# A change to a kernel

A Trainium2 kernel in raw Bass. Each change is traced through the code before it is run; then its result is given, and at the end why.

## The inputs

From the reference program:

~~~python
kernel_name = 'mk_decoder_postln_d1_seqx_r4_4b40fe'
~~~

The reference program's inputs, by name, type and shape:

~~~text
x: float32 [4, 1024, 256]
ctx_1024: float32 [4, 64, 256]
L0_attn_Wq: float32 [256, 256]
L0_attn_bq: float32 [256]
L0_attn_Wk: float32 [256, 256]
L0_attn_bk: float32 [256]
L0_attn_Wv: float32 [256, 256]
L0_attn_bv: float32 [256]
L0_attn_Wo: float32 [256, 256]
L0_attn_bo: float32 [256]
L0_xattn_Wq: float32 [256, 256]
L0_xattn_bq: float32 [256]
L0_xattn_Wkv: float32 [512, 256]
L0_xattn_bkv: float32 [512]
L0_xattn_Wo: float32 [256, 256]
L0_xattn_bo: float32 [256]
L0_ffn_ln1_w: float32 [256]
L0_ffn_ln1_b: float32 [256]
L0_ffn_w_qkv: float32 [256, 768]
L0_ffn_w_proj: float32 [256, 256]
L0_ffn_ln2_w: float32 [256]
L0_ffn_ln2_b: float32 [256]
L0_ffn_gate_w: float32 [256, 8]
L0_ffn_gate_b: float32 [8]
L0_ffn_w1: float32 [8, 256, 1024]
L0_ffn_w2: float32 [8, 1024, 256]
~~~

## The kernel

This version passes the check below. Parts that the changes do not touch are left out, as marked.

~~~python
from contextlib import ExitStack
import numpy as np
import concourse.bass as bass
from concourse import mybir
F32 = mybir.dt.float32
BF16 = mybir.dt.bfloat16
I32 = mybir.dt.int32
U32 = mybir.dt.uint32
ALU = mybir.AluOpType
ACT = mybir.ActivationFunctionType
AX = mybir.AxisListType
ds = bass.ds
B, S, D, H = 4, 1024, 256, 16
# ... lines 14 to 16 left out
NT = B * TPB
# ... lines 18 to 30 left out
def project_and_attend(nc, ctx, t, dram):
    def sb(name, shape, dt=F32):
        return ctx.enter_context(nc.sbuf_tensor("sb_m_" + name, shape, dt))
    def sem(name):
        return ctx.enter_context(nc.semaphore("m_" + name))
# ... lines 36 to 39 left out
    ps, pz, ident, v_all, y_all = t["ps"], t["pz"], t["ident"], t["v_all"], t["y_all"]
# ... lines 41 to 93 left out
    with nc.Block() as block:
# ... lines 95 to 180 left out
        def _(pe):
            pe.wait_ge(w_in, 48)
            def turn_tiles(b):
                if b > 0:
                    pe.wait_ge(xs_done, b)
                for n in range(TPB):
                    for k in range(KT):
                        tr = pe.transpose(ps[2 * (n // 4) + k][:, n % 4 * P:(n % 4 + 1) * P],
                                          xs[:, n, k * P:(k + 1) * P], ident[:, :])
# ... lines 190 to 203 left out
            def values(b, i):
# ... lines 205 to 209 left out
                bank = ps[(4, 5, 6, 5)[i // 2] if last else 4 + i // 2]
                for k in range(KT):
                    mm = pe.matmul(bank[:, i % 2 * D:(i % 2 + 1) * D], xT[b % 2][:, k, i * P:(i + 1) * P],
# ... lines 213 to 224 left out
            def slot(s, par, it, edge):
# ... lines 226 to 285 left out
                def maxima():
# ... lines 287 to 293 left out
                    pe.matmul(maxima_bank(s)[0:TPB, 0:P], mx[:, (par - 1) % 2, :],
                              ident[:, :], start=True, stop=True).then_inc(mxT_done, 1)
                def results():
# ... lines 297 to 303 left out
                    for r in range(2):
                        for c in range(0, P, 32):
                            tr = pe.matmul(ps[rotating("yT")][c:c + 32, r * P:(r + 1) * P],
                                           y_raw[:, r * P + c:r * P + c + 32], ident[:, :], start=True, stop=True,
# ... lines 308 to 337 left out
        def _(act):
# ... lines 339 to 352 left out
            def take_values(b, bank, first, banks):
                act.activation(v_all[:, b * H:(b + 1) * H, first:first + 2 * banks, :],
                               pz[:, bank:bank + banks, :].rearrange("p q (r h d) -> p h (q r) d", r=2, h=H),
# ... lines 356 to 476 left out
def autocorrelation(nc, ctx, t, dram):
    def sb(name, shape, dt=F32):
        return ctx.enter_context(nc.sbuf_tensor("sb_" + name, shape, dt))
    def sem(name):
        return ctx.enter_context(nc.semaphore(name))
    X, ps, pz = t["X"], t["ps"], t["pz"]
# ... lines 483 to 557 left out
    BANKS = (6, 7, 4, 5)
    SEQ = (2, 3, 6, 7, 0, 4, 1, 5)
    CHUNKS = ((2, 4, 4), (0, 1, 6), (1, 2, 8))
    with nc.Block() as block:
        @block.sync
        def _(sp):
# ... lines 564 to 585 left out
            sp.dma_start(t["ident"][:, :], dram["ident"]).then_inc(t["common_in"], 16)
# ... lines 587 to 599 left out
            sp.wait_ge(t["common_in"], 17)
        @block.gpsimd
        def _(pool):
            pool.memset(t["neg_half"][:, :], -0.5).then_inc(t["common_in"], 1)
# ... lines 604 to 614 left out
        def _(pe):
# ... lines 616 to 640 left out
            def batch(b, last):
# ... lines 642 to 649 left out
                for i, f in enumerate(SEQ):
                    r, q = f // 4, f % 4
                    bank = ps[BANKS[i % 4]]
# ... lines 653 to 656 left out
                    for k in range(KT):
                        mm = pe.matmul(bank[:, :], xfT[:, k, r, q * P:(q + 1) * P], w_qk[:, k, :],
                                       start=(k == 0), stop=(k == KT - 1 and f != 3))
                    if f == 3:
                        mm = pe.matmul(bank[:, :], f0[:, :], b_qk[:, :], start=False, stop=True)
# ... lines 662 to 680 left out
                    pe.matmul(even[:, 0:P - 1], cross[:, 7, cs], inv_even[:, 1, 0:P - 1], start=True, stop=True)
                    pe.matmul(even[:, P - 1:256], cross[:, 3, cs], inv_even[:, 0, :], start=True, stop=False)
                    pe.matmul(even[:, P - 1:256], cross[0:1, 7, cs], inv_even[0:1, 4, :], start=False, stop=True)
                    for h in range(2):
                        mm = pe.matmul(even[:, 256 + h * P:256 + (h + 1) * P], cross[:, 2 + 4 * h, cs], inv_even[:, 2 + h, 0:P],
                                       start=True, stop=True)
                    mm.then_inc(inv_even_done, 1)
                pe.wait_ge(cross_done, 3 * b + 3)
                for c in range(KT):
                    cs = slice(c * P, (c + 1) * P)
                    pe.wait_ge(qk_copied, 8 * b + 7 + c)
                    for r in range(2):
                        for k in range(2):
                            mm = pe.matmul(ps[BANKS[2 + c]][:, r * 256:(r + 1) * 256], cross[:, 4 * r + k, cs],
                                           inv_odd[:, 2 * r + k, :], start=(k == 0), stop=(k == 1))
                    mm.then_inc(inv_odd_done, 1)
            pe.wait_ge(fwd_in, 32)
            turn_back(0)
            forward(0)
            pe.wait_ge(qk_in, 64)
            for b in range(B):
                batch(b, b == B - 1)
            pe.wait_ge(kv_in, 96)
            pe.wait_ge(vwo_copied, B)
            for c in range(KT):
                for k in range(KT):
                    mm = pe.matmul(ps[c][:, 0:B * C], w_kv[:, k, c * P:(c + 1) * P], ctxT[:, k, :],
                                   start=(k == 0), stop=(k == KT - 1))
                mm.then_inc(v_done, 1)
            pe.wait_ge(zeroed, 3)
            for n, b in enumerate((2, 3, 0, 1)):
                if n >= 2:
                    pe.wait_ge(v_copied, KT + n - 1)
                def of_half(row, half):
                    return row.rearrange("p (j q d) -> p j q d", q=2, d=DK)[:, :, half, :]
                for k in range(KT):
                    for half in range(2):
                        pe.matmul(ps[b][C * half:C * half + C, 0:P], ctxT[:, k, b * C:(b + 1) * C],
                                  of_half(w_kv[:, k, D:2 * D], half), start=(k == 0), stop=False)
                for half in range(2):
                    mm = pe.matmul(ps[b][C * half:C * half + C, 0:P], ones_row[:, :], of_half(bias_v[:, :], half),
                                   start=False, stop=True)
                mm.then_inc(v_done, 1)
# ... lines 724 to 729 stand in the diff
            with pe.If(general > 0):
                pe.wait_ge(gen_weights, G)
                for b in range(B):
                    for i in range(1, TPB):
                        n = b * (TPB - 1) + i - 1
                        if n >= 4:
                            pe.wait_ge(gen_added, n - 3)
                        for k in range(KT):
                            mm = pe.matmul(ps[n % 4][:, 0:D], w_sort[:, b * KT + k, i * P:(i + 1) * P],
                                           vwo[:, b * KT + k, :], start=(k == 0), stop=(k == KT - 1))
                        mm.then_inc(gen_y, 1)
                pe.nop()
            pe.wait_ge(weights, 1)
            for b in range(B):
                for k in range(KT):
                    mm = pe.matmul(ps[4 + b][:, 0:D], w_sort[:, b * KT + k, 0:P], vwo[:, b * KT + k, :],
                                   start=(k == 0), stop=(k == KT - 1))
                mm.then_inc(y_done, 1)
        @block.scalar
        def _(act):
            def turned(b):
                for c in range(KT):
                    act.wait_ge(spectrum, 4 * b + 2 * c + 1)
                    act.activation(xfT[:, c, :, 0:256], ps[c][:, :].rearrange("p (r n) -> p r n", r=2),
                                   ACT.Identity).then_inc(spectrum_T, 1)
                    act.wait_ge(spectrum, 4 * b + 2 * c + 2)
                    for h in range(2):
                        act.activation(xfT[:, c, :, 256 + h * P:256 + (h + 1) * P],
                                       ps[2 + c][:, h * 256:(h + 1) * 256].rearrange("p (r n) -> p r n", r=2),
                                       ACT.Identity).then_inc(spectrum_T, 1)
            def batch(b, last):
                need(act, cross_done, 3 * b)
                if last:
                    act.wait_ge(v_in, 80)
                    for c in range(KT):
                        act.wait_ge(v_done, c + 1)
                        act.activation(vT[:, c, :], ps[c][:, 0:B * DK], ACT.Identity, bias=b_v[:, c:c + 1]).then_inc(v_copied, 1)
                for i, f in enumerate(SEQ):
                    act.wait_ge(qk_done, 8 * b + i + 1)
                    act.activation(qk[:, f, :], ps[BANKS[i % 4]][:, :], ACT.Identity).then_inc(qk_copied, 1)
                if not last:
                    turned(b + 1)
                else:
# ... lines 773 to 915 left out
            dve.tensor_scalar(tail[:, 1:2], tail[:, 0:1], EXP_ZERO, None, ALU.is_ge).then_inc(tail_done, 1)
            dve.wait_ge(tail_counted, 1)
            dve.tensor_copy(tail_flag[:, :], ps[7][0:1, 0:1]).then_inc(tail_done, 1)
            dve.wait_ge(exps, 1)
            ch.link(dve.tensor_reduce(wsum[:, :], e8[:, :, :], AX.X, ALU.add))
            ch.link(dve.reciprocal(wrec[:, :], wsum[:, :]))
            dve.wait_ge(zeroed, 2)
            ch.link(dve.tensor_tensor(w_sort[:, :, 0:TOP], e8[:, :, :],
                                      wrec[:, :].unsqueeze(2).broadcast_to([P, G, TOP]), ALU.mult))
            dve.wait_ge(tail_done, 3)
            dve.wait_ge(bo_added, B)
            general = dve.value_load(tail_flag[0:1, 0:1], min_val=0, max_val=P)
            with dve.If(general > 0):
                gs = Chain(dve, sort_steps)
                gs.link(dve.tensor_scalar(neg_m[:, :], m8[:, :, 0], -1.0, None, ALU.mult))
                STEPS = S // TOP
                for g in range(G):
                    with dve.Fori(0, STEPS) as i:
                        st = Chain(dve, sort_steps, 1 + g * STEPS * 2 + i * 2)
                        st.link(dve.max(cur8[:, :], corr[:, g, :]))
                        dve.tensor_copy(w_sort[:, g, ds(i * TOP, TOP)], cur8[:, :])
                        st.link(dve.match_replace(corr[:, g, :], cur8[:, :], corr[:, g, :], LOWEST))
                    dve.sem_inc(sorted_done, 1)
                for g in range(G):
                    dve.wait_ge(gen_exps, g + 1)
                    gs2 = Chain(dve, sort_steps, 1 + G * STEPS * 2 + g)
                    gs2.link(dve.reciprocal(wrec[:, g:g + 1], wsum[:, g:g + 1]))
                    dve.tensor_scalar(w_sort[:, g, :], w_sort[:, g, :], wrec[:, g:g + 1], None,
                                      ALU.mult).then_inc(gen_weights, 1)
                for b in range(B):
                    for i in range(1, TPB):
                        n = b * (TPB - 1) + i - 1
                        dve.wait_ge(gen_y, n + 1)
                        dve.tensor_tensor(X[:, b * TPB + i, :], X[:, b * TPB + i, :], ps[n % 4][:, 0:D],
                                          ALU.add).then_inc(gen_added, 1)
                dve.wait_ge(gen_added, B * (TPB - 1))
                dve.nop()
            dve.sem_inc(weights, 1)
            for b in range(B):
                dve.wait_ge(y_done, b + 1)
                dve.tensor_tensor(X[:, b * TPB, :], X[:, b * TPB, :], ps[4 + b][:, 0:D], ALU.add)
    with nc.Block() as block:
        @block.gpsimd
# ... lines 959 to 964 stand in the diff
    row_stats(dve, ch, tiles, stats, spare, count)
    moments(dve, ch, stats, mv, spare, count)
def row_stats(dve, ch, tiles, stats, spare, count):
    alone(dve, spare)
    for n in range(count):
        last = dve.bn_stats(stats[:, n, :], tiles[:, n, :])
    ch.link(last)
def moments(dve, ch, stats, mv, spare, count):
    alone(dve, spare)
    for n in range(count):
        last = dve.bn_aggr(mv[:, n, :], stats[:, n, :])
    ch.link(last)
    ch.link(dve.tensor_scalar(mv[:, :, 1], mv[:, :, 1], EPS, None, ALU.add))
def cross_attention(nc, ctx, t, dram):
    def sb(name, shape, dt=F32):
        return ctx.enter_context(nc.sbuf_tensor("sb_b_" + name, shape, dt))
    def sem(name):
        return ctx.enter_context(nc.semaphore("b_" + name))
    X, ps, pz, ident, neg_half = t["X"], t["ps"], t["pz"], t["ident"], t["neg_half"]
    w_q, w_o, bias_q, bias_o = t["cross_wq"], t["cross_wo"], t["cross_bq"], t["cross_bo"]
    C = dram["ctxT"].shape[1] // B
    HP = H // 2
    kblk = t["kblk_mem"][:, :, :].rearrange("p (c b) n -> p c b n", c=KT)
    vblk = t["vblk_mem"][:, :, 0:HP * 2 * DK].rearrange("p b (j w) -> p b j w", w=2 * DK)
    GT = 4
    NG = NT // GT
    assert TPB == 2 * GT and HP == 8 and KT == 2
    stats = sb("stats", [P, GT, 6])
    mv = sb("mv", [P, 2, GT, 2])
    rstd = sb("rstd", [P, 2, GT])
    shift = sb("shift", [P, 2, GT])
    stats_c = sb("stats_c", [P, GT, 6])
    mv_c = sb("mv_c", [P, GT, 2])
    rstd_c = sb("rstd_c", [P, GT])
    shift_c = sb("shift_c", [P, GT])
    ones_pair = sb("ones_pair", [P, 2 * DK])
    xs = sb("xs", [P, 2, GT, D])
    xT = sb("xT", [P, KT, 2, 2 * P])
    qT = sb("qT", [P, KT, 2, GT * P])
    mx = sb("mx", [P, 2, H])
    pr = sb("pr", [P, 2, H, C])
    prT = sb("prT", [P, 2, HP, P])
    rec = sb("rec", [P, D])
# ... lines 1008 to 1039 left out
    with nc.Block() as block:
# ... lines 1041 to 1045 left out
        def _(pool):
# ... lines 1047 to 1070 left out
            for n in range(SLOTS):
                g, r = n // GT, n % GT
                if r == 0 and g + 2 < NG:
                    power(g + 2)
                if g + 2 < NG:
# ... lines 1076 to 1081 left out
        def _(pe):
            def piece(p, bank):
                kind, m = p
                if kind == "turn":
                    pe.wait_ge(xs_done, 2 * m + 2)
                    for k in range(KT):
                        for n in range(2):
                            mm = pe.transpose(bank[:, (2 * k + n) * P:(2 * k + n + 1) * P],
                                              xs[:, m // 2 % 2, m % 2 * 2 + n, k * P:(k + 1) * P], ident[:, :])
                else:
                    part = int(kind == "query1")
                    pe.wait_ge(piece_copied, NUMBER["turn", m] + 1)
                    for k in range(KT):
                        mm = pe.matmul(bank[:, 0:2 * P], w_q[:, k, part * P:(part + 1) * P], xT[:, k, m % 2, :],
                                       start=(k == 0), stop=(k == KT - 1))
                mm.then_inc(piece_done, 1)
            def score(n):
                g, r, b = n // GT, n % GT, n // TPB
                if r % 2 == 0:
                    pe.wait_ge(piece_copied, NUMBER["query1", n // 2] + 1)
                need(pe, shifted, n - 1)
                for c in range(KT):
                    for half in range(2):
                        rows = slice(64 * half, 64 * half + 64)
                        mm = pe.matmul(ps[2 * (n % 2) + half][:, c * 256:(c + 1) * 256], qT[rows, c, g % 2, r * P:(r + 1) * P],
                                       kblk[rows, c, b, :], start=True, stop=True, skip_group_check=True)
                mm.then_inc(scores, 1)
            def turn_weights(n):
                pe.wait_ge(probs, n + 1)
                need(pe, probsT_copied, n)
                for j in range(HP):
                    tr = pe.transpose(ps[4 + j // 4][:, j % 4 * P:(j % 4 + 1) * P],
                                      pr[:, n % 2, 2 * j:2 * j + 2, :].rearrange("p h c -> p (h c)"), ident[:, :])
                tr.then_inc(probsT, 1)
            def products(n):
                pe.wait_ge(probsT_copied, n + 1)
                need(pe, yT_done, n)
                for sums in range(2):
                    for j in range(HP):
                        jj = pair(j)
                        at = 2 * DK * (jj % 4)
                        mm = pe.matmul(ps[6][at:at + 2 * DK, sums * D + jj // 4 * P:sums * D + (jj // 4 + 1) * P],
                                       (vblk[:, n // TPB, jj, :], ones_pair[:, :])[sums], prT[:, n % 2, j, :],
                                       start=True, stop=True, skip_group_check=True)
                mm.then_inc(pv, 1)
            def project(n, bank_used_by):
                pe.wait_ge(yT_done, n + 1)
                if bank_used_by:
                    pe.wait_ge(piece_copied, NUMBER[bank_used_by[-1]] + 1)
                need(pe, out_copied, n)
# ... lines 1132 to 1137 stand in the diff
                piece(p, ps[4 + NUMBER[p] % 4])
            pe.wait_ge(ones_set, 3)
            for n in range(SLOTS):
                if n < NT:
                    score(n)
                turns, queries = pieces_of(n)
                for p in turns:
# ... lines 1145 to 1150 stand in the diff
                    need(pe, out_copied, n - 2)
                    pe.wait_ge(piece_copied, NUMBER[p])
                    piece(p, ps[7])
                if 0 <= n - 1 < NT:
                    products(n - 1)
                if 0 <= n - 2 < NT:
                    project(n - 2, turns + queries)
        @block.scalar
        def _(act):
            def norm(m):
                G, r = m // GT, m % GT
                if r == 0:
                    act.wait_ge(shift_done, G + 1)
                if G >= 2:
                    act.wait_ge(piece_done, NUMBER["turn", (m - 2 * GT) // 2] + 1)
                    act.wait_ge(bo_added, m - 2 * GT + 1)
                act.activation(xs[:, G % 2, r, :], X[:, m, :], ACT.Identity, bias=shift[:, G % 2, r:r + 1],
                               scale=rstd[:, G % 2, r:r + 1]).then_inc(xs_done, 1)
            def take(p, bank):
                kind, m = p
                act.wait_ge(piece_done, NUMBER[p] + 1)
                if kind == "turn":
                    act.activation(xT[:, :, m % 2, :], bank[:, :].rearrange("p (k n) -> p k n", k=KT),
                                   ACT.Identity).then_inc(piece_copied, 1)
                else:
                    part = int(kind == "query1")
                    act.activation(qT[:, part, m // 2 % 2, m % 2 * 2 * P:(m % 2 + 1) * 2 * P], bank[:, 0:2 * P], ACT.Identity,
                                   bias=bias_q[:, part:part + 1]).then_inc(piece_copied, 1)
            def close(c):
                part, own = c % 2, c // 2
                act.wait_ge(close_shift, c + 1)
                for r in range(GT):
                    m = part * GT + r
                    act.activation((X, t["xs_c"])[own][:, m, :], X[:, m, :], ACT.Identity, bias=shift_c[:, r:r + 1],
                                   scale=rstd_c[:, r:r + 1]).then_inc(x_done, 1)
            for m in range(GT):
                norm(m)
            for p in EARLY:
                take(p, ps[4 + NUMBER[p] % 4])
            for m in range(GT, 2 * GT):
                norm(m)
            for n in range(SLOTS):
                g, r = n // GT, n % GT
# ... lines 1194 to 1207 left out
                if g + 2 < NG:
# ... lines 1209 to 1216 left out
        def _(dve):
# ... lines 1218 to 1259 left out
            for n in range(SLOTS):
# ... lines 1261 to 1263 left out
                if r == 0 and g + 2 < NG:
# ... lines 1265 to 1273 left out
                if g + 3 < NG:
# ... lines 1275 to 1280 left out
def project_qkv(nc, ctx, t, dram):
    def sb(name, shape, dt=F32):
        return ctx.enter_context(nc.sbuf_tensor("sb_c_" + name, shape, dt))
    def sem(name):
        return ctx.enter_context(nc.semaphore("c_" + name))
    X, ps, pz, ident, neg_half, v_all = t["X"], t["ps"], t["pz"], t["ident"], t["neg_half"], t["v_all"]
# ... lines 1287 to 1302 left out
    with nc.Block() as block:
# ... lines 1304 to 1337 left out
        def _(pe):
            pe.wait_ge(w_in, 48)
            with pe.Fori(0, B) as b:
                pe.wait_ge(xs_done, 2 * b + 1)
                for n in range(TPB):
                    for k in range(KT):
                        tr = pe.transpose(ps[2 * (n // 4) + k][:, n % 4 * P:(n % 4 + 1) * P],
                                          xs[:, n, k * P:(k + 1) * P], ident[:, :])
# ... lines 1346 to 1425 left out
def self_attention(nc, ctx, t, dram):
    def sb(name, shape, dt=F32):
        return ctx.enter_context(nc.sbuf_tensor("sb_m_" + name, shape, dt))
    def sem(name):
        return ctx.enter_context(nc.semaphore("m_" + name))
    ps, pz, ident, v_all, y_all = t["ps"], t["pz"], t["ident"], t["v_all"], t["y_all"]
# ... lines 1432 to 1465 left out
    with nc.Block() as block:
# ... lines 1467 to 1517 left out
        def _(pe):
            pe.wait_ge(set_up, 3)
            def slot(s, par, it, edge):
# ... lines 1521 to 1578 left out
                def maxima():
# ... lines 1580 to 1584 left out
                    pe.matmul(ps[rotating("mxT")][0:TPB, 0:P], mx[:, (par - 1) % 2, :],
                              ident[:, :], start=True, stop=True).then_inc(mxT_done, 1)
                def results():
# ... lines 1588 to 1594 left out
                    for r in range(2):
                        for c in range(0, P, 32):
                            tr = pe.matmul(ps[rotating("yT")][c:c + 32, r * P:(r + 1) * P],
                                           y_raw[:, r * P + c:r * P + c + 32], ident[:, :], start=True, stop=True,
# ... lines 1599 to 1670 left out
def gate(nc, ctx, t, dram):
    def sb(name, shape, dt=F32):
        return ctx.enter_context(nc.sbuf_tensor("sb_g_" + name, shape, dt))
    def sem(name):
        return ctx.enter_context(nc.semaphore("g_" + name))
    X, ps, pz, ident, neg_half, y_all, logits = (t[n] for n in (
        "X", "ps", "pz", "ident", "neg_half", "y_all", "logits"))
    E = dram["gate_w"].shape[1]
    GT = 4
    NG = NT // GT
    assert TPB == 2 * GT and E == NG
# ... lines 1682 to 1707 left out
    with nc.Block() as block:
        @block.sync
        def _(sp):
# ... lines 1711 to 1714 left out
            for g in range(NG):
# ... lines 1716 to 1719 left out
                sp.wait_ge(zs_done, g + 1)
                sp.dma_start(z_rows, zs[:, g % 2, :, :]).then_inc(z_stored[g % 2], 16)
                sp.dma_start(t["w2"][:, g, :, :], dram["w2"][g].rearrange("(k p) n -> p k n", p=P)).then_inc(t["w2_in"], 16)
            for q in z_stored:
                sp.wait_ge(q, 16 * NG // 2)
            sp.wait_ge(stored, 16 * NG)
        @block.gpsimd
        def _(pool):
            for g in range(NG):
                need(pool, zs_done, g - 1)
                pool.wait_ge(var_done, g + 1)
                pool.tensor_tensor(rstd[:, g % 2, :], mv[:, g % 2, :, 1], neg_half[:, 0:GT], ALU.pow).then_inc(rstd_done, 1)
        @block.tensor
        def _(pe):
            def turn(g):
                pe.wait_ge(ys_done, g + 1)
                need(pe, yT_copied, g)
                for n in range(GT):
                    for k in range(KT):
                        tr = pe.transpose(ps[k][:, n * P:(n + 1) * P], ys[:, g % 2, n, k * P:(k + 1) * P], ident[:, :])
                tr.then_inc(yT_done, 1)
            def project(g):
                pe.wait_ge(yT_copied, g + 1)
                for n in range(GT):
                    if n % 2 == 0:
                        need(pe, res_done, 2 * g - 1 + n // 2 if g else 0)
                    for k in range(KT):
                        mm = pe.matmul(ps[2 + n // 2][:, n % 2 * D:(n % 2 + 1) * D], yT[:, g % 2, k, n * P:(n + 1) * P],
                                       w[:, k, :], start=(k == 0), stop=(k == KT - 1))
                    if n % 2 == 1:
                        mm.then_inc(out_done, 1)
            def turn_normed(g):
                pe.wait_ge(zs_done, g + 1)
                need(pe, zT_copied, 2 * g)
                for n in range(GT):
                    for k in range(KT):
                        tr = pe.transpose(ps[4 + k][:, n * P:(n + 1) * P], zs[:, g % 2, n, k * P:(k + 1) * P], ident[:, :])
                tr.then_inc(zT_done, 1)
            def score(g):
                pe.wait_ge(zT_copied, 2 * g + 2)
                need(pe, logits_copied, g)
                for n in range(GT):
                    for k in range(KT):
# ... lines 1763 to 1777 stand in the diff
        def _(act):
            def gather(g):
                need(act, yT_done, g - 1)
                act.activation(ys[:, g % 2, :, :].rearrange("p n (h d) -> p h n d", h=H),
                               y_all[:, g // 2 * H:(g // 2 + 1) * H, g % 2 * GT:(g % 2 + 1) * GT, :],
                               ACT.Identity).then_inc(ys_done, 1)
            def take(g):
                act.wait_ge(yT_done, g + 1)
                need(act, out_done, 2 * g - 2)
                act.activation(yT[:, g % 2, :, :], pz[:, 0:2, :], ACT.Identity).then_inc(yT_copied, 1)
            gather(0)
            gather(1)
            take(0)
            act.wait_ge(w_in, 16 * len(loads))
            for g in range(NG + 2):
                if g + 1 < NG:
                    take(g + 1)
                if 0 <= g - 1 < NG:
                    need(act, logits_done, g - 2)
                    act.wait_ge(zT_done, g)
                    for k in range(KT):
                        act.activation(zT[:, (g - 1) % 2, k, :], ps[4 + k][:, :], ACT.Identity,
                                       bias=ln_b[:, k:k + 1], scale=ln_w[:, k:k + 1]).then_inc(zT_copied, 1)
                if g + 2 < NG:
                    gather(g + 2)
        @block.vector
        def _(dve):
            def residual(g, j):
                rows = X[:, g * GT + 2 * j:g * GT + 2 * j + 2, :]
                out = ps[2 + j][:, :].rearrange("p (r d) -> p r d", r=2)
                dve.wait_ge(out_done, 2 * g + j + 1)
                dve.tensor_tensor(x3[:, g % 2, 2 * j:2 * j + 2, :], rows, out, ALU.add).then_inc(x3_done, 1)
                dve.scalar_tensor_tensor(out=rows, in0=rows, scalar=2.0, in1=out,
                                         op0=ALU.mult, op1=ALU.add).then_inc(res_done, 1)
            def statistics(g):
                dve.wait_ge(x3_done, 2 * g + 2)
                layer_stats(dve, Chain(dve, dve_steps, 3 * g), x3[:, g % 2, :, :], stats, mv[:, g % 2, :, :], spare, GT)
                dve.sem_inc(var_done, 1)
            def norm(g):
                need(dve, z_stored[g % 2], 16 * (g // 2))
                need(dve, zT_done, g - 1)
                dve.wait_ge(rstd_done, g + 1)
                for n in range(GT):
# ... lines 1821 to 1824 left out
            for g in range(NG + 2):
                if g < NG:
                    residual(g, 0)
                if 0 <= g - 1 < NG:
                    norm(g - 1)
                if g < NG:
# ... lines 1831 to 1836 left out
def route(nc, ctx, t, dram):
    def sb(name, shape, dt=F32):
        return ctx.enter_context(nc.sbuf_tensor("sb_r_" + name, shape, dt))
    def sem(name):
        return ctx.enter_context(nc.semaphore("r_" + name))
    ps, ident, logits, owner, token_from, token_to = (t[n] for n in (
        "ps", "ident", "logits", "owner", "token_from", "token_to"))
    E = dram["gate_w"].shape[1]
    J = dram["slot"].shape[1]
    before, prefer, count, token, slot_no = (t["tables"][n] for n in ("before", "prefer", "count", "token", "slot"))
# ... lines 1847 to 1857 left out
    place = sb("place", [P, E, NT])
    total_i = sb("total_i", [P, E], I32)
    blocks_i = sb("blocks_i", [P, E], I32)
    blocks = sb("blocks", [P, E])
    blocks_until = sb("blocks_until", [P, E])
    base = sb("base", [P, E])
    reached = sb("reached", [P, E])
    owner_col = sb("owner_col", [P, 1])
    row = sb("row", [P, NT])
    row_i = sb("row_i", [P, NT], I32)
    in_block_i = sb("in_block_i", [P, NT], I32)
    in_block = sb("in_block", [P, NT], BF16)
    block_at = sb("block_at", [P, NT], BF16)
    left = sb("left", [P, NT])
    left_i = sb("left_i", [P, NT], I32)
    part_i = sb("part_i", [P, 2, NT], I32)
    part = sb("part", [P, 2, NT], BF16)
    own_slot = sb("own_slot", [P, J])
    places = sb("places", [P, P, CH], BF16)
    block_starts = sb("block_starts", [P, J, NT], BF16)
    at_block = sb("at_block", [P, J, NT], BF16)
    left_at = sb("left_at", [P, 2, J, NT], BF16)
    at_place = sb("at_place", [P, P, NT], BF16)
    low = sb("low", [P, J])
    found = sb("found", [P, J])
    spare_slot = sb("spare_slot", [P, J])
    moved = sb("moved", [P, J])
    ones_set, tables_made, owner_done, hot_done, counted, steps, at_done, found_done = (sem(n) for n in (
        "ones_set", "tables_made", "owner_done", "hot_done", "counted", "steps", "at_done", "found_done"))
    assert B * S + J * P < 1 << 16 and J <= P and B * S <= 256 * 256
    with nc.Block() as block:
        @block.sync
        def _(sp):
            sp.wait_ge(owner_done, 2)
            for j in range(len(w1_in) - 1):
                e = sp.value_load(owner[0:1, j:j + 1], min_val=0, max_val=E - 1)
                sp.dma_start(w1[:, j, :, :], dram["w1"][ds(e, 1), :, :].rearrange("o (k p) n -> p (o k) n", p=P)).then_inc(w1_in[j], 16)
        @block.gpsimd
        def _(pool):
            pool.memset(every[:, :], 1.0).then_inc(ones_set, 1)
            pool.memset(going_on[:, :, :], 1.0).then_inc(ones_set, 1)
            pool.wait_ge(ones_set, 2)
            pool.memset(going_on[:, :, 0:1], 0.0).then_inc(ones_set, 1)
            pool.wait_ge(tables_in, TABLES)
# ... lines 1902 to 1907 stand in the diff
                      start=True, stop=False)
            pe.wait_ge(hot_done, 2)
            pe.matmul(ps[1][:, 0:E], every[:, :], until[:, :, NT - 1], start=True, stop=True).then_inc(counted, 1)
            pe.matmul(ps[0][:, 0:E * NT], every[:, :], until[:, :, :].rearrange("p e n -> p (e n)"),
# ... lines 1912 to 1923 stand in the diff
            act.activation(block_starts[:, :, :], count[:, 0:J].unsqueeze(2).broadcast_to([P, J, NT]),
                           ACT.Identity, scale=float(P)).then_inc(tables_made, 1)
            act.activation(places[:, :, :], count[:, :].unsqueeze(2).broadcast_to([P, P, CH]),
                           ACT.Identity).then_inc(tables_made, 1)
        @block.vector
        def _(dve):
            dve.wait_ge(tables_in, TABLES)
            ch = Chain(dve, steps)
            def over_e(ap):
                return ap.unsqueeze(1).broadcast_to([P, E, NT])
            def over_n(ap):
                return ap.unsqueeze(2).broadcast_to([P, E, NT])
            ch.link(dve.tensor_reduce(best[:, :], logits[:, :, :], AX.X, ALU.max))
            ch.link(dve.tensor_tensor(ranked[:, :, :], logits[:, :, :].rearrange("p n e -> p e n"), over_e(best[:, :]),
                                      ALU.is_equal))
            ch.link(dve.tensor_tensor(ranked[:, :, :], ranked[:, :, :], over_n(prefer[:, :]), ALU.mult))
            ch.link(dve.tensor_reduce(rank[:, :], ranked[:, :, :].rearrange("p e n -> p n e"), AX.X, ALU.max))
            dve.tensor_tensor(hot[:, :, :], over_e(rank[:, :]), over_n(prefer[:, :]), ALU.is_equal).then_inc(hot_done, 1)
            dve.wait_ge(hot_done, 1)
            dve.wait_ge(ones_set, 3)
            dve.tensor_tensor_scan(until[:, :, :].rearrange("p e n -> p (e n)"), going_on[:, :, :].rearrange("p e n -> p (e n)"),
                                   hot[:, :, :].rearrange("p e n -> p (e n)"), 0.0, ALU.mult, ALU.add).then_inc(hot_done, 1)
            ch.link(dve.tensor_scalar(left[:, :], token[:, :], -1.0, float(B * S), ALU.mult, ALU.add))
            ch.link(dve.tensor_copy(left_i[:, :], left[:, :]))
            dve.tensor_scalar(part_i[:, 0, :], left_i[:, :], 8, None, ALU.logical_shift_right)
            ch.link(dve.tensor_scalar(part_i[:, 1, :], left_i[:, :], 255, None, ALU.bitwise_and))
            dve.tensor_copy(part[:, :, :], part_i[:, :, :])
            dve.tensor_scalar(own_slot[:, :], slot_no[:, :], -float(B * S), None, ALU.add)
            dve.wait_ge(counted, 1)
            ch.link(dve.tensor_scalar(total_i[:, :], ps[1][:, 0:E], float(P - 1), None, ALU.add))
            ch.link(dve.tensor_scalar(blocks_i[:, :], total_i[:, :], P.bit_length() - 1, None, ALU.logical_shift_right))
            ch.link(dve.tensor_copy(blocks[:, :], blocks_i[:, :]))
            ch.link(dve.tensor_tensor_scan(blocks_until[:, :], every[:, 0:E], blocks[:, :], 0.0, ALU.mult, ALU.add))
            dve.tensor_scalar(reached[:, :], blocks_until[:, :], token[:, 0:1], None, ALU.is_le)
            ch.link(dve.tensor_tensor(base[:, :], blocks_until[:, :], blocks[:, :], ALU.subtract))
            dve.tensor_reduce(owner_col[:, :], reached[:, :], AX.X, ALU.add).then_inc(owner_done, 1)
            dve.wait_ge(counted, 2)
            ch.link(dve.scalar_tensor_tensor(out=place[:, :, :], in0=over_n(base[:, :]), scalar=float(P),
                                             in1=ps[0][:, 0:E * NT].rearrange("p (e n) -> p e n", e=E),
                                             op0=ALU.mult, op1=ALU.add))
            ch.link(dve.tensor_tensor(ranked[:, :, :], place[:, :, :], hot[:, :, :], ALU.mult))
            ch.link(dve.tensor_reduce(row[:, :], ranked[:, :, :].rearrange("p e n -> p n e"), AX.X, ALU.add))
            dve.wait_ge(counted, 3)
            dve.tensor_scalar(owner[:, :], ps[3][0:1, 0:J], float(E - 1), None, ALU.min).then_inc(owner_done, 1)
# ... lines 1968 to 1990 left out
def experts(nc, ctx, t, dram):
    def sb(name, shape, dt=F32):
        return ctx.enter_context(nc.sbuf_tensor("sb_e_" + name, shape, dt))
    def sem(name):
        return ctx.enter_context(nc.semaphore("e_" + name))
    ps, ident, owner, w2, w2_in, neg_half, token_from, token_to = (t[n] for n in (
        "ps", "ident", "owner", "w2", "w2_in", "neg_half", "token_from", "token_to"))
    E, _, HID = dram["w1"].shape
# ... lines 1999 to 2019 left out
    with nc.Block() as block:
# ... lines 2021 to 2054 left out
            gather_x(0)
            gather_z(2)
            gather_x(1)
            gather_x(2)
            gather_z(W)
            for j in range(J):
                if j + W + 1 < J:
                    gather_z(j + W + 1)
                scatter(j)
                if j + W < J:
                    gather_x(j + W)
            for q in range(W):
                pool.wait_ge(stored[q], 16 * (J // W))
        @block.tensor
        def _(pe):
            def turn(j):
                q = j % W
                pe.wait_ge(z_in[q], 16 * (j // W + 1))
                if j > 0:
                    pe.wait_ge(xT_copied, 2 * j)
                for k in range(KT):
                    tr = pe.transpose(ps[7][:, k * P:(k + 1) * P], z[:, q, k * P:(k + 1) * P], ident[:, :])
                tr.then_inc(xT_done, 1)
            def up(j):
                q = j % W
                pe.wait_ge(xT_copied, 2 * (j + 1))
                pe.wait_ge(w1_in[q], 16 * (j // W + 1))
                for m in range(HT):
                    for k in range(KT):
                        mm = pe.matmul(ps[2 * q + m // 4][:, m % 4 * P:(m % 4 + 1) * P],
                                       w1[:, q, k, m * P:(m + 1) * P], xT[:, q, k, :], start=(k == 0), stop=(k == KT - 1))
                    if m % 4 == 3:
                        mm.then_inc(h_done, 1)
            def owner_of(j):
                return pe.value_load(owner[0:1, j:j + 1], min_val=0, max_val=E - 1)
            def down(j, e):
                q = j % W
                pe.wait_ge(summed, 1 + j)
                for m in range(HT):
                    if m % 4 == 0:
                        pe.wait_ge(h_copied, 2 * j + m // 4 + 1)
                    if m == HT - 2 and j + 1 < J:
                        after = owner_of(j + 1)
                    mm = pe.matmul(ps[6][:, 0:D], hT[:, q, m, :],
# ... lines 2099 to 2105 stand in the diff
            e = owner_of(0)
            for j in range(J):
                if j + 1 < J:
                    up(j + 1)
                if j + 2 < J:
                    turn(j + 2)
                e = down(j, e)
        @block.scalar
        def _(act):
            for j in range(J):
                q = j % W
                for h in range(2):
                    act.wait_ge(h_done, 2 * j + h + 1)
                    act.activation(hT[:, q, 4 * h:4 * h + 4, :], ps[2 * q + h][:, :].rearrange("p (m n) -> p m n", m=4),
                                   ACT.Gelu_apprx_tanh).then_inc(h_copied, 1)
        @block.vector
        def _(dve):
            dve.sem_inc(summed, 1)
            def turned(j, q):
                dve.wait_ge(xT_done, j + 1)
                for k in range(KT):
                    dve.tensor_scalar(xT[:, q, k, :], ps[7][:, k * P:(k + 1) * P], ln_w[:, k:k + 1], ln_b[:, k:k + 1],
                                      ALU.mult, ALU.add).then_inc(xT_copied, 1)
            def result(j, it, q):
                dve.wait_ge(y_done, j + 1)
                dve.wait_ge(x_in[q], 16 * (it + 1))
                dve.tensor_tensor(x[:, q, :], x[:, q, :], ps[6][:, 0:D], ALU.add).then_inc(summed, 1)
                dve.wait_ge(summed, 1 + j + 1)
                alone(dve, spare)
                dve.bn_stats(stats[:, :], x[:, q, :]).then_inc(dve_steps, 1)
                dve.wait_ge(dve_steps, 3 * j + 1)
                alone(dve, spare)
                dve.bn_aggr(mv[:, :], stats[:, :]).then_inc(dve_steps, 1)
                dve.wait_ge(dve_steps, 3 * j + 2)
                dve.tensor_scalar(mv[:, 1:2], mv[:, 1:2], EPS, None, ALU.add).then_inc(dve_steps, 1)
                dve.wait_ge(dve_steps, 3 * j + 3)
                dve.sem_inc(var_done, 1)
                dve.wait_ge(rstd_done, j + 1)
                if it > 0:
                    dve.wait_ge(stored[q], 16 * it)
                dve.tensor_scalar(y[:, q, :], x[:, q, :], mv[:, 0:1], rstd[:, 0:1], ALU.subtract, ALU.mult).then_inc(normed, 1)
            dve.wait_ge(tables_in, 16 * len(t["tables"]))
            turned(0, 0)
            turned(1, 1)
# ... lines 2150 to 2153 left out
def decoder(nc, dram, out):
# ... lines 2155 to 2163 left out
    with ExitStack() as ctx:
        def sb(name, shape, dt=F32):
            return ctx.enter_context(nc.sbuf_tensor(name, shape, dt))
        t = {}
        pz = ctx.enter_context(nc.psum_tensor("banks", [P, 8, 512], F32))
        t["pz"], t["ps"] = pz, [pz[:, i, :] for i in range(8)]
        t["X"] = sb("X", [P, NT, D])
        t["ident"] = sb("ident_sb", [P, P])
        t["neg_half"] = sb("neg_half", [P, TPB])
        t["spare"] = ctx.enter_context(nc.semaphore("spare"))
        t["common_in"] = ctx.enter_context(nc.semaphore("common_in"))
# ... lines 2175 to 2184 left out
        with ExitStack() as attention:
# ... lines 2186 to 2198 left out
            t["w2_in"] = attention.enter_context(nc.semaphore("w2_in"))
            t["tables_in"] = attention.enter_context(nc.semaphore("tables_in"))
            t["tables"] = {name: attention.enter_context(nc.sbuf_tensor("table_" + name, [P, dram[name].shape[1]], F32))
                           for name in ("before", "prefer", "starts", "count", "token", "slot", "ln2_w", "ln2_b")}
# ... lines 2203 to 2233 left out
    return tuple(np.ascontiguousarray(m, np.float32) for m in (
        fwd_odd, np.concatenate([f2, f0, mirror], 0), inv_odd, inv_even.reshape(5 * P, P + 1)))
def kernel(**inputs):
# ... lines 2237 to 2249 left out
    arrays = {
        "fwd_odd": fwd_odd, "fwd_even": fwd_even, "inv_odd": inv_odd, "inv_even": inv_even, "f0": at_zero,
        "head_mask": (p[:, None] // DK == np.arange(TOP)[None]).astype(np.float32),
        "ident": np.eye(P, dtype=np.float32),
# ... lines 2254 to 2256 left out
        "count": np.tile(np.arange(P, dtype=np.float32), (P, 1)),
# ... lines 2258 to 2284 left out
~~~

## The check

Each version is built for the chip and then run in the instruction-level simulator with its race detector on. The run must end, and the outputs must be finite and agree with the reference within bounds. A version can fail by a data race, a semaphore race, a deadlock, NaN or inf, wrong values, a read of memory that it has not written, or a refusal by the build. The simulator fills memory that was never written with NaN and refuses most reads of bytes that still belong to an earlier tile.

## Change 1, to the kernel above

~~~diff
--- before.py
+++ after.py
@@ -724,6 +724,8 @@
             pe.wait_ge(tail_done, 2)
             pe.wait_ge(zeroed, 1)
             pe.matmul(ps[7][0:1, 0:1], tail[:, 1:2], ones[:, :], start=True, stop=True).then_inc(tail_counted, 1)
+            pe.wait_ge(t["common_in"], 17)
+            stay_awake(pe, t["ident"], ps[6], 7)
             pe.wait_ge(tail_done, 3)
             pe.wait_ge(vwo_copied, B)
             general = pe.value_load(tail_flag[0:1, 0:1], min_val=0, max_val=P)
@@ -959,6 +961,9 @@
         def _(pool):
             for signal in (sort_steps, sorted_done, gen_exps, gen_weights, gen_y, gen_added):
                 pool.sem_clear(signal)
+def stay_awake(pe, ident, bank, count):
+    for _ in range(count):
+        pe.matmul(bank[:, 384:512], ident[:, :], ident[:, :], start=True, stop=True)
 def alone(eng, spare):
     eng.sem_inc(spare, 1)
 def layer_stats(dve, ch, tiles, stats, mv, spare, count=TPB):
@@ -1132,6 +1137,7 @@
                 for k in range(KT):
                     mm = pe.matmul(ps[7][:, 0:D], yT[:, n % 2, k, :], w_o[:, k, :], start=(k == 0), stop=(k == KT - 1))
                 mm.then_inc(out_done, 1)
+            stay_awake(pe, ident, ps[0], 24)
             for p in EARLY:
                 if p == EARLY[4]:
                     pe.wait_ge(piece_copied, 1)
@@ -1145,6 +1151,8 @@
                     need(pe, out_copied, n - 2)
                     pe.wait_ge(piece_copied, NUMBER[p])
                     piece(p, ps[7])
+                if n == 1:
+                    stay_awake(pe, ident, ps[4], 10)
                 if 0 <= n - 1 < NT:
                     turn_weights(n - 1)
                 for p in queries:
@@ -1763,15 +1771,21 @@
                         mm = pe.matmul(ps[6][:, n * E:(n + 1) * E], zT[:, g % 2, k, n * P:(n + 1) * P], w_gate[:, k, :],
                                        start=(k == 0), stop=(k == KT - 1))
                 mm.then_inc(logits_done, 1)
+            stay_awake(pe, ident, ps[7], 9)
             turn(0)
+            stay_awake(pe, ident, ps[7], 5)
             pe.wait_ge(w_in, 16 * len(loads))
             for g in range(NG + 2):
                 if g < NG:
                     project(g)
                 if g + 1 < NG:
                     turn(g + 1)
+                if g >= NG:
+                    stay_awake(pe, ident, ps[7], 7)
                 if 0 <= g - 2:
                     score(g - 2)
+                if g == NG:
+                    stay_awake(pe, ident, ps[7], 3)
                 if 0 <= g - 1 < NG:
                     turn_normed(g - 1)
         @block.scalar
@@ -1902,6 +1916,7 @@
             pool.tensor_tensor(before_less[:, :], before[:, :], every[:, :], ALU.subtract).then_inc(ones_set, 1)
         @block.tensor
         def _(pe):
+            stay_awake(pe, ident, ps[7], 8)
             pe.wait_ge(ones_set, 4)
             pe.wait_ge(hot_done, 1)
             pe.matmul(ps[0][:, 0:E * NT], before_less[:, :], hot[:, :, :].rearrange("p e n -> p (e n)"),
@@ -1912,12 +1927,18 @@
                       start=False, stop=True).then_inc(counted, 1)
             pe.wait_ge(owner_done, 1)
             pe.matmul(ps[3][0:1, 0:J], owner_col[:, :], ident[:, 0:J], start=True, stop=True).then_inc(counted, 1)
+            for link in range(13, 21):
+                pe.wait_ge(steps, link)
+                stay_awake(pe, ident, ps[7], 1 if 16 <= link < 20 else 2)
             for n in range(NT):
                 if n % CH == 0:
                     pe.wait_ge(at_done, n // CH + 1)
                 mm = pe.matmul(ps[2][:, 0:2 * J], at_place[:, :, n], left_at[:, :, :, n].rearrange("p q j -> p (q j)"),
                                start=(n == 0), stop=(n == NT - 1))
             mm.then_inc(found_done, 1)
+            for link in range(21, 25):
+                pe.wait_ge(steps, link)
+                stay_awake(pe, ident, ps[7], 1)
         @block.scalar
         def _(act):
             act.wait_ge(tables_in, TABLES)
@@ -2099,7 +2120,9 @@
                                    w2[:, ds(e, 1), m, :].rearrange("p o n -> p (o n)"), start=(m == 0), stop=(m == HT - 1))
                 mm.then_inc(y_done, 1)
                 return after if j + 1 < J else None
+            stay_awake(pe, ident, ps[5], 18)
             turn(0)
+            stay_awake(pe, ident, ps[5], 3)
             up(0)
             turn(1)
             pe.wait_ge(w2_in, 16 * E)
~~~

### Trace

1. The hunks in order:
 - autocorrelation, PE: a wait on `common_in` for 17, then seven identity products into `ps[6]`, columns 384:512.
 - new module function `stay_awake(pe, ident, bank, count)`; it touches no semaphore.
 - cross_attention, PE: 24 products into `ps[0]` before `for p in EARLY`.
 - cross_attention, slot n = 1: ten products into `ps[4]` before `turn_weights(0)`.
 - gate, PE: products into `ps[7]` around `turn(0)` and inside the g loop.
 - route, PE: eight products into `ps[7]`; waits on `steps` 13..20 before the found products and 21..24 after them, with products after each.
 - experts, PE: 18 and 3 products into `ps[5]` around `turn(0)`.

2. Is the new instruction legal? Both operands are `ident[:, :]`, `[P, P]` F32 in SBUF. The output is 128 F32 columns, 384:512, which is 512 bytes inside one 2 KiB bank. `start=True, stop=True` closes each group at once. By the Trainium skill on PSUM, the first-matmul flag clears the bits of the whole bank, so an open group in the same bank would lose its sum. Each site therefore needs a bank with no open group and no reader on another engine that is left unordered with the new products.

3. autocorrelation, ident. Its DMA does `.then_inc(t["common_in"], 16)` and the memset adds 1, so 17 is the full sum and cannot be met by the memset plus part of the DMA. Sync waits for the same 17. Neither increment waits on PE. The bytes are written before use.

4. autocorrelation, `ps[6]`. Its earlier users are `ps[BANKS[0]]` for q/k (copied by ACT into `qk`) and possibly the inverse bank `even`, whose binding is not printed. PE has passed `tail_done` 2. The printed DVE increment follows `tail[:, 1:2]`, computed from the tail statistic of the correlation. That chain consumes the q/k copies and inverse results. The value projections use `ps[2], ps[3], ps[0], ps[1]`, and `vwo_copied` B was waited on before them. DVE meanwhile reads `ps[7][0:1, 0:1]`, another bank. Later `ps[4 + b]` with b = 2 writes `ps[6]` from the same engine with `start=(k == 0)`, and DVE reads it only after `y_done` 3. The general branch uses `ps[n % 4]`. This closes, except that the reads of `even` are inferred through the data chain.

5. cross_attention, `ps[0]`. The products stand first in the block. Readers of `ps[0]` there come after `scores`, and `score(0)` is a later PE write with its own start. By the Trainium skill on TensorE, matmuls start and complete in program order. The preceding Block has ended. No group is open.

6. cross_attention, `ps[4]` at n = 1. EARLY pieces go to `ps[4 + NUMBER[p] % 4]`, so piece 0 and piece 4 land in `ps[4]`, and ACT reads them in `take`. Could ACT still be reading piece 4 when the ten products run? Formerly the next writer of `ps[4]` was `turn_weights(0)`, behind `pe.wait_ge(probs, n + 1)`, which comes after all EARLY takes. The new writes stand before that wait. `score(0)` waits for `NUMBER["query1", 0] + 1`, at most 4 if query1 of pair 0 precedes pair 1's queries, while piece 4 needs 5. `score(1)` waits for nothing relevant.

7. What else could order it is the turns loop: `pe.wait_ge(piece_copied, NUMBER[p])` before `piece(p, ps[7])`. Any turn in slot 0 or 1, or a query in slot 0, has a number beyond EARLY, so that wait covers piece 4. ACT takes EARLY before `norm(4)`, so EARLY can hold only turns 0 and 1, with their queries at most. Pair 2 is then needed by `score(4)`, with three pieces to spread over slots 0..3; a turn at slot 0 fits xs tiles 4 and 5, normed before ACT's loop. `pieces_of` is left out, so this stays the open point. A two-slot period per pair makes an early turn likely.

8. gate, `ps[7]`. PE uses `ps[0..1]` for turns, `ps[2..3]` for project, `ps[4..5]` for turn_normed, `ps[6]` for logits. ACT reads `pz[:, 0:2]` and `ps[4 + k]`; DVE reads `ps[2 + j]`. Nothing printed reads `ps[7]`. At g = 0 none of the in-loop calls run; at g = 8 there are 7 plus 3, at g = 9 there are 7. No wait is moved, so no cycle appears. Closed by the bank list.

9. route, banks. PE writes `ps[0]`, `ps[1]`, `ps[3]`, `ps[2]`. The first eight products precede everything, and `ident` was already an operand. The group in `ps[0]` with `stop=False` is not interrupted in its own bank. The later products stand before or after the `ps[2]` accumulation, in `ps[7]`.

10. route, `steps`. Can 20 be reached before the found products? Counting links: best 1, ranked 2, ranked 3, rank 4, left 5, left_i 6, part_i 7, total_i 8, blocks_i 9, blocks 10, blocks_until 11, base 12, place 13, ranked 14, row 15. Link 13 needs `counted` 2, and `owner` needs `counted` 3; PE issues all three before its new loop. Thus 13..15 are reached. Links 16..24 lie in omitted lines. The work left before `at_done` is row_i, its block and place parts, casts, at_block and left_at, which fits about five links; found, low, spare_slot and moved fit four after. The split at 20 against 21 matches that, but a `found_done` wait before link 20 would deadlock. Only DVE advances the printed chain, so the waits are on one ordered source.

11. experts, `ps[5]`. `up(j)` uses `ps[2 * q + m // 4]`, which reaches bank 5 if q reaches 2. The new products stand before `up(0)`, so no ACT read of `ps[5]` exists yet, and `up(2)` is a later write on the same engine. `turn(0)` uses `ps[7]`, down uses `ps[6]`. Closed by the order in the block.

12. Weighing. No certain fault appears. The riskiest new access is the `ps[4]` write at n = 1, ahead of the `probs` wait; the likely closing line is `pe.wait_ge(piece_copied, NUMBER[p])` in the turns loop. Second is `pe.wait_ge(steps, 20)`. The forecast is a pass, with a race at `ps[4]` as the main alternative.

Verdict before the run: it passes the check (chance of passing: 77 in 100).

### Result

The version passed the check. It also gave the right result on a Trainium2 chip.

## Why change 1 passed

A near version failed with a data race:

~~~text
PsumBankConflict: PSUM bank conflict (core 0): DVE READ(banks) and the earlier PE WRITE(banks) both use PSUM bank 7, partitions 0-31, and nothing orders them: the earlier instruction is PE instruction #12776 and engine DVE is only synchronized with PE instructions through #12773.
Prior Instruction I-26288 :  PE Matmult out=[dt.float32@banks_set+3968:[[4096, 128], [1, 128]]] in=[dt.float32@ident_sb_set:[[128, 128], [1, 128]], dt.float32@ident_sb_set:[[128, 128], [1, 128]]] start_tensor_calc=True stop_tensor_calc=True tile_size=(128, 128) tile_position=(0, 0) 
[cut]
~~~

From that version to this one:

~~~diff
--- before.py
+++ after.py
@@ -2121,7 +2121,7 @@
                 mm.then_inc(y_done, 1)
                 return after if j + 1 < J else None
-            stay_awake(pe, ident, ps[7], 18)
+            stay_awake(pe, ident, ps[5], 18)
             turn(0)
-            stay_awake(pe, ident, ps[7], 3)
+            stay_awake(pe, ident, ps[5], 3)
             up(0)
             turn(1)
~~~

The easiest place to break was the three products in `experts` between `turn(0)` and `up(0)`. `turn(0)` signals `xT_done` on its last transpose into `ps[7]`, and DVE then reads `ps[7]` in `turned(0, 0)` after `dve.wait_ge(xT_done, j + 1)`.

In the near version the products wrote `ps[7]` after that signal. The message puts the write at element 3968 = 7 * 512 + 384, from PE #12776, with DVE synchronized only through #12773. The gap of three matches `stay_awake(pe, ident, ps[7], 3)`, so #12773 is likely the signalling transpose. DVE reads columns 0:256 and the products write 384:512, but the conflict is by bank. That rule is in the message and in the Trainium skill on PSUM: guard by bank and quadrant, not by address.

The passing line is `stay_awake(pe, ident, ps[5], 3)`. Printed accesses to bank 5 in `experts` come through `ps[2 * q + m // 4]` and `ps[2 * q + h]`, so at q = 2. `up(0)` uses banks 0 and 1. ACT first reads bank 5 at j = 2, h = 1, after `h_done` 6, later than these products on PE, whose matmuls complete in program order. The 18 products before `turn(0)` precede the signal, so the message does not concern them.

The trace in hindsight. The forecast was right. Step 11 decided it: it put the `ps[5]` products before any ACT read and named `ps[7]` as the bank of `turn(0)`, without noting that DVE reads that bank at once. Step 12 ranked the `ps[4]` write first, while the near version failed in `experts`. Step 3 rested on unseen lines before the `ident` DMA, step 4 on the unprinted binding of `even`, step 7 on `pieces_of`, and step 10 on the omitted links 16 to 24. The pass settles for the simulator that the `ps[4]` write is ordered and that the `steps` waits end; the chip run gave the right result as well.

To carry over. When filler matmuls are added to PE after an instruction whose semaphore releases a reader, check that their bank differs from the one being read; disjoint columns of that bank do not help.
